# Four transformer layers, then routed experts and sixteen-head causal attention

A Trainium2 kernel in raw Bass, and a series of changes to it. Each change is traced through the code, then its result is given.

The kernel processes two batches of 1024 tokens of width 128 with one hand-written instruction stream per engine, ordered against each other by named semaphores whose thresholds count work items. The tensor engine fills two PSUM banks `vecb` for the vector engine and two two-bank `actb` for ScalarE. Each counts its reads in `vec_read` or `act_read`, and fills are counted in `vec_full` or `act_full`. In each of the four layers, attention runs over eight groups of four heads: `pass_a` feeds the row maxima, `pass_b` computes shifted scores, ScalarE exponentiates them into the three slots of `prob`, and `pv` accumulates into `ctxb` two slots later. GpSimd supplies norm scales, bias rows and staged values in `vst`; afterwards come the MoE turns and a loop over sixteen 64-wide heads.

## The inputs

The reference program's inputs, by name, type and shape:

~~~text
L0_attn_x: float32 [2, 1024, 128]
L0_attn_Wq: float32 [4, 128, 128]
L0_attn_bq: float32 [4, 128]
L0_attn_Wk: float32 [4, 128, 128]
L0_attn_bk: float32 [4, 128]
L0_attn_Wv: float32 [4, 128, 128]
L0_attn_bv: float32 [4, 128]
L0_attn_Wo: float32 [4, 128, 128]
L0_attn_bo: float32 [4, 128]
L0_attn_u_bias: float32 [4, 16, 8]
L0_attn_W1: float32 [4, 512, 128]
L0_attn_b1: float32 [4, 512]
L0_attn_W2: float32 [4, 128, 512]
L0_attn_b2: float32 [4, 128]
L0_attn_ln1_w: float32 [4, 128]
L0_attn_ln1_b: float32 [4, 128]
L0_attn_ln2_w: float32 [4, 128]
L0_attn_ln2_b: float32 [4, 128]
L0_ffn_W: float32 [128, 128]
L0_ffn_b: float32 [128]
L0_ffn_lora_down: float32 [4, 100]
L0_ffn_lora_up: float32 [50, 4]
L0_ffn_down_aux: float32 [100, 128]
L0_ffn_up_aux: float32 [128, 50]
L1_attn_wq: float32 [16, 64, 128]
L1_attn_wk: float32 [16, 64, 128]
L1_attn_wv: float32 [16, 64, 128]
L1_attn_wo: float32 [128, 1024]
L1_ffn_gate_w: float32 [8, 128]
L1_ffn_wg: float32 [8, 128, 176]
L1_ffn_wu: float32 [8, 128, 176]
L1_ffn_wd: float32 [8, 176, 128]
L1_ffn_swg: float32 [128, 352]
L1_ffn_swu: float32 [128, 352]
L1_ffn_swd: float32 [352, 128]
~~~

## The kernel

This version passes the check below. Parts that the changes do not touch are left out, as marked.

~~~python
from contextlib import ExitStack
import numpy as np
import concourse.bass as bass
from concourse import mybir
F32 = mybir.dt.float32
BF16 = mybir.dt.bfloat16
ALU = mybir.AluOpType
ACT = mybir.ActivationFunctionType
AX_X = mybir.AxisListType.X
P = 128
NB, S, D = 2, 1024, 128
T = NB * S
NT = T // P
CH = 512
NC = T // CH
TPC = CH // P
LAYERS, H0, HD0, FF = 4, 16, 8, 512
GH = 4
NG = NB * H0 // GH
GPB = NG // NB
NF = FF // P
TERMS = [(0, 0), (0, 1), (0, 2), (1, 0), (1, 1), (2, 0)]
HALF = len(TERMS) * HD0
KROWS = 2 * HALF
KMAX = KROWS + 2
SB_ = S // P
SCALE0 = HD0 ** -0.5
NEG = -1.0e30
H1, HD1 = 16, 64
SCALE1 = HD1 ** -0.5
NE, INTER, SHARED = 8, 176, 352
HID = NE * INTER + SHARED
NHC = -(-HID // P)
LORA_R, LORA_D, LORA_U = 4, 100, 50
WQ, WQS, WK, WV, WO = range(5)
VC = ["bq", "bqs", "u", "us", "bk", "ln1w", "ln1b", "ln2w", "ln2b", "b1_0", "b1_1", "b1_2", "b1_3"]
COL = {n: i for i, n in enumerate(VC)}
NVC = len(VC)
VB = {"bv": 0, "bo": 1, "b2": 2}
SB_ = S // P
STEPS = [(c, jb, max(c * CH, jb * P), (c + 1) * CH - max(c * CH, jb * P))
         for c in range(S // CH) for jb in range((c + 1) * TPC)]
NS = len(STEPS)
DIAG = [jb * P >= c * CH for c, jb, _, _ in STEPS]
C_END = [max(s for s in range(NS) if STEPS[s][0] == c) for c in range(S // CH)]
ATILES = [(ib, k0, min((ib + 1) * P - k0, CH), (ib + 1) * P - k0 <= CH)
          for ib in range(SB_) for k0 in range(0, (ib + 1) * P, CH)]
LAG = 2
SLOTS = NS + LAG
A_LIST = [(r, *a) for a in ATILES for r in range(GH)]
NA = len(A_LIST)
A_PER = 4
T_SLOT = [C_END[0] + LAG + 2, SLOTS - 1]
M_SLOT = -(-NA // A_PER) - 1
def group_items(last):
    out = []
    for slot in range(SLOTS):
        if not last:
            out += [(slot, "A", i) for i in range(slot * A_PER, min((slot + 1) * A_PER, NA))]
            if slot == M_SLOT:
                out.append((slot, "M", 0))
        out += [(slot, "T", c) for c in range(S // CH) if T_SLOT[c] == slot]
    return out
V_LN, V_PROJ, V_A = NC, 3 * NC, NA + 1
V_GROUP = V_A + S // CH
V_ATT = V_A + (NG - 1) * V_GROUP + S // CH
V_LAYER = V_LN + V_PROJ + V_ATT + 4 * NC
V_START = 2 * NC + 3
V_G0 = V_LN + V_PROJ + V_A
V_POST = V_LN + V_PROJ + V_ATT
A_K, A_B, A_G = NC // 2, NS * GH // 2, 2 * NF
A_LAYER = A_K + NG * A_B + A_G
USES = [len(range(u, NG, 3)) for u in range(3)]
# ... lines 74 to 80 left out
OUT_W = D + 1
OUT_SPLIT = [list(range(NB * TPC))[i:i + CH // OUT_W] for i in range(0, NB * TPC, CH // OUT_W)]
O_SLOT = [C_END[0] + LAG1 + 2, SLOTS1 - 1]
M1_SLOT = A1_FIRST - 1 + -(-NA1 // A1_PER)
V_TILES = CH // HD1
V1_PROJ = NC + NT // V_TILES
def head_items(last):
    out = []
    for slot in range(SLOTS1):
        if not last:
            if slot < A1_FIRST:
                out += [(slot, "P", i) for i in range(2 * slot, min(2 * slot + 2, V1_PROJ))]
            else:
                n = (slot - A1_FIRST) * A1_PER
                out += [(slot, "A", i) for i in range(n, min(n + A1_PER, NA1))]
            if slot == M1_SLOT:
                out.append((slot, "M", 0))
        out += [(slot, "O", (c, k)) for c in range(S // CH) if O_SLOT[c] == slot for k in range(len(OUT_SPLIT))]
    return out
V_R = V_START + LAYERS * V_LAYER
V_MOE = V_R + NC + 1 + NC
MOE_J = 2 * NC
MOE_TURNS = NHC // 2
MOE_V = 2 * MOE_J
V_H = V_MOE + MOE_TURNS * MOE_V
V_H0 = V_H + V1_PROJ + NA1 + 1
V1_HEAD = len(head_items(False))
A_MOE = LAYERS * A_LAYER
A_H = A_MOE + MOE_TURNS * MOE_J
# ... lines 110 to 112 left out
assert len(group_items(False)) == V_GROUP and V_LAYER % 2 == 0 and A_LAYER % 2 == 0
def at(items, kind, which):
    return [i for i, (_, k, w) in enumerate(items) if (k, w) == (kind, which)][0]
def m_item(g):
    return V_G0 - 1 if g == 0 else V_G0 + (g - 1) * V_GROUP + at(group_items(False), "M", 0)
def t_item(g, c):
    return V_G0 + g * V_GROUP + at(group_items(g == NG - 1), "T", c)
N_ROUTE = 24
def down_at(j):
    return 2 * j + 2 if j < MOE_J - 1 else 2 * MOE_J - 1
def up_at(j):
    return max(2 * j - 1, 0)
def build(nc, x_d, wa_d, w1_d, w2_d, vc_d, vb_d, wt_d, fb_d, ld_d, da_d, lu_d, ua_d, rot_d, pos_d,
          qkv1_d, wo1_d, gate_d, moe_d, out_d):
    q_scr = nc.dram_tensor("q_scr", [NB, H0, KROWS, S], BF16, kind="Internal").ap()
    k_scr = nc.dram_tensor("k_scr", [NB, H0, HALF, S], BF16, kind="Internal").ap()
    p_scr = nc.dram_tensor("p_scr", [3, HD0, S], BF16, kind="Internal").ap()
    with ExitStack() as ctx:
        def sb(name, shape, dt=F32):
            return ctx.enter_context(nc.sbuf_tensor(name, shape, dt))
        def sem(name):
            return ctx.enter_context(nc.semaphore(name))
        vecb = [ctx.enter_context(nc.psum_tensor(f"vecb{i}", [P, CH], F32)) for i in range(2)]
        actb = [ctx.enter_context(nc.psum_tensor(f"actb{i}", [P, 2, CH], F32)) for i in range(2)]
        ctxb = ctx.enter_context(nc.psum_tensor("ctxb", [P, 2, CH], F32))
# ... lines 138 to 175 left out
        qst = big[:, 0:3 * GH * S // 2].bitcast(BF16).rearrange("p (u h t) -> p u h t", u=3, h=GH)
        prob = pbuf[:, :].rearrange("p (u h t) -> p u h t", u=3, h=GH)
        pparts = pbuf[:, :].bitcast(BF16).rearrange("p (x k t) -> p x k t", x=2, k=3)
        parts = {"k": kp[:, :, :], "q": pparts[:, 0], "r": pparts[:, 1]}
        whole = {"k": kf, "q": qf, "r": rf}
        mw = vst[:, :, :, :, :].rearrange("p u a b c -> p (u a b c)")[:, 0:2 * 4 * P].rearrange("p (u d) -> p u d", u=2)
        wT = hid[0:NE + 1, 3, :]
        moeb = pbuf[:, 0:6 * CH].rearrange("p (x u t) -> p x u t", x=3, u=2)
        prob1 = pbuf[:, :].rearrange("p (u b t) -> p u b t", u=P1BUF, b=NB)
        osb1 = att[:, :, :].rearrange("p t d -> p (t d)").rearrange("p (c b t) -> p c b t", c=2, b=NB)
        wof = wa[:, :, :].rearrange("p a d -> p (a d)")[:, 0:2 * OUT_W].rearrange("p (u d) -> p u d", u=2)
        vh = [vtok[:, :, :], xn[:, :, :]]
        wr = kst[:, :, :, :].rearrange("p u h t -> p (u h t)").bitcast(F32)[:, 0:14 * NT * NE]\
            .rearrange("p (k t e) -> p k t e", k=14, t=NT)
        names = {}
        def s(name):
            if name not in names:
                names[name] = sem(name)
            return names[name]
        def vec_read(idx):
            return idx + 3
        act_read = vec_read
        def alone(eng, name):
            eng.sem_inc(s(name), 1)
        block = ctx.enter_context(nc.Block())
        UNITS = [(b, w) for b in range(NB) for w in ("k", "q", "r")]
        NU = len(UNITS)
        SCR = NB * 3 * len(TERMS)
        POS_DMAS = 1 + 3 * GH * len(TERMS)
        @block.sync
        def _(sp):
            def load(dst, src, name):
                sp.dma_start(dst, src).then_inc(s(name), 16)
# ... lines 209 to 226 left out
            def stack_load(g):
                u, (b, hg) = g % 3, divmod(g, GPB)
                hs = slice(hg * GH, (hg + 1) * GH)
                load(qst[0:KROWS, u], q_scr[b, hs].rearrange("h r t -> r h t"), f"stack_in{u}")
                load(kst[HALF:KROWS, u], k_scr[b, hs].rearrange("h r t -> r h t"), f"stack_in{u}")
# ... lines 232 to 264 left out
            def head_weights(hd, par):
                load(w1[:, par * 3 * HD1:(par + 1) * 3 * HD1], qkv1_d[hd], f"head_in{par}")
                load(wof[0:HD1 + 1, par, :], wo1_d[hd], f"head_in{par}")
            def max_row(hd, par, m_idx):
                sp.wait_ge(s("vec_read"), vec_read(m_idx))
                load(hid[HD1:HD1 + 1, 2 * par, :].rearrange("p (i t) -> p i t", t=P), nm1[:, :], "maxrow1_in")
# ... lines 271 to 286 left out
        def _(pool):
# ... lines 288 to 305 left out
            def ln_rstd(n, eps):
                pool.wait_ge(s("ln_aggr"), NT * (n + 1))
                alone(pool, "pool_seen")
                pool.tensor_scalar(vare[:, :], mv[:, :, 1], eps, None, ALU.add).then_inc(s("ln_eps"), 1)
                pool.wait_ge(s("ln_eps"), n + 1)
                pool.tensor_tensor(rstd[:, :], vare[:, :], half[:, :], ALU.pow).then_inc(s("ln_rstd"), 1)
# ... lines 312 to 318 left out
            with pool.Fori(0, LAYERS) as l:
# ... lines 320 to 333 left out
                def add_row(which, n_ln):
                    pool.wait_ge(s("ln_xn"), NT * (n_ln + 1))
                    row = vb[:, which:which + 1, :].to_broadcast([P, NT, D])
                    pool.tensor_tensor(h[:, :, :], h[:, :, :], row, ALU.add).then_inc(s("bias_added"), 1)
                def stage_v(g):
                    b, hg = divmod(g, GPB)
                    pool.wait_ge(s("prob_read"), 3 + (l * NG + max(g - 1, 0)) * NS)
                    alone(pool, "pool_seen")
                    src = vtok[:, b * SB_:(b + 1) * SB_, hg * GH * HD0:(hg + 1) * GH * HD0]
                    pool.tensor_copy(vst[:, g % 2, :, :, 0:HD0],
                                     src.rearrange("p t (h d) -> p t h d", h=GH)).then_inc(s("vst_ready"), 1)
                pool.wait_ge(s("vec_read"), vec_read(V_START + l * V_LAYER + V_LN + V_PROJ - 1))
                for g in range(2):
                    stage_v(g)
                pool.wait_ge(s("weights_in"), 80 * (l + 1))
                add_row(VB["bo"], 1 + 2 * l)
                for g in range(2, NG):
                    stage_v(g)
                ln_rstd(2 + 2 * l, 1e-6)
                add_row(VB["b2"], 2 + 2 * l)
            ln_rstd(1 + 2 * LAYERS, 1e-5)
        @block.scalar
        def _(act):
            act.sem_inc(s("act_read"), 2)
            act.sem_inc(s("ctx_read"), 2)
            act.wait_ge(s("pos_in"), 16)
            act.activation(kp[0:HD0, 0, 0:S], kf[0:HD0, 0:S], ACT.Copy).then_inc(s("pos_part1"), 1)
            act.wait_ge(s("pos_remainder"), 1)
            act.activation(kp[0:HD0, 1, 0:S], kf[0:HD0, 0:S], ACT.Copy).then_inc(s("pos_part2"), 1)
            act.wait_ge(s("pos_out"), 16)
            with act.Fori(0, LAYERS) as l:
# ... lines 365 to 367 left out
                for b in range(NB):
                    act.wait_ge(s("act_full"), base + b + 1)
                    act.activation(kf[:, b * S:(b + 1) * S], actb[b % 2][:, :, :].rearrange("p a t -> p (a t)"),
                                   ACT.Identity, bias=vc[:, COL["bk"]:COL["bk"] + 1]).then_inc(s("act_read"), 1)
                for n in range(NU + 1):
                    if n < NU:
                        b, w = UNITS[n]
                        col = slice(b * S, (b + 1) * S)
                        if w == "k":
                            act.wait_ge(s("act_read"), act_read(base + b))
                        else:
                            act.wait_ge(s("vec_read"), vec_read(vbase + V_LN + (b + 1) * NC - 1))
# ... lines 380 to 386 left out
                    def evacuate(c):
                        act.wait_ge(s("prob_read"), 3 + (l * NG + g) * NS + C_END[c] + 1)
                        if g:
                            act.wait_ge(s("vec_full"), vbase + t_item(g - 1, c) + 1)
                        act.activation(osb[:, c, :], ctxb[:, c, :], ACT.Copy).then_inc(s("ctx_read"), 1)
# ... lines 392 to 410 left out
            with act.Fori(0, MOE_TURNS) as i:
                for j in range(MOE_J):
                    act.wait_ge(s("act_full"), A_MOE + i * MOE_J + j + 1)
                    act.activation(moeb[:, 0, j % 2, :], actb[j % 2][:, 0, :], ACT.Silu).then_inc(s("silu"), 1)
                    act.activation(moeb[:, 1, j % 2, :], actb[j % 2][:, 1, :], ACT.Copy).then_inc(s("act_read"), 1)
            def head(hd, last):
                items = head_items(last)
                for st, (c, jb, i0, w) in enumerate(STEPS):
                    k = hd * NS + st
                    act.wait_ge(s("act_full"), A_H + k + 1)
                    act.wait_ge(s("prob_read"), PV0 + k - P1BUF + 1)
                    act.activation(prob1[:, st % P1BUF, :, 0:w], actb[st % 2][:, :, 0:w], ACT.Exp,
                                   scale=SCALE1).then_inc(s("act_read"), 1)
                    if st == C_END[0] + LAG1:
                        evacuate1(hd, 0)
                evacuate1(hd, 1)
            def evacuate1(hd, c):
                act.wait_ge(s("prob_read"), PV0 + hd * NS + C_END[c] + 1)
                o_at = at(head_items(False), "O", (c, len(OUT_SPLIT) - 1))
                act.wait_ge(s("vec_full"), V_H0 + (hd - 1) * V1_HEAD + o_at + 1)
                act.activation(osb1[0:HD1 + 1, c, :, :], ctxb[0:HD1 + 1, :, :], ACT.Copy).then_inc(s("ctx_read"), 1)
            with act.Fori(0, H1) as hd:
                head(hd, False)
        @block.tensor
        def _(pe):
            pe.sem_inc(s("prob_read"), 3)
            pe.wait_ge(s("ident_set"), 3)
            def vec_bank(idx, par):
                pe.wait_ge(s("vec_read"), idx + 1)
                return vecb[par % 2]
            def transposes(idx, par, src, c, n_ln):
                pe.wait_ge(s("ln_xn"), NT * n_ln + TPC * (c + 1))
                bank = vec_bank(idx, par)
                for j in range(TPC):
                    mm = pe.transpose(bank[:, j * P:(j + 1) * P], src[:, c * TPC + j, :], ident[:, :])
                mm.then_inc(s("vec_full"), 1)
            def add_mask(scores):
                return pe.matmul(scores, identb[:, :], bmask[:, :], start=False, stop=True)
# ... lines 449 to 453 left out
            pe.matmul(bank[0:LORA_R, 0:D], lws[0:LORA_D, 0:LORA_R], lw[0:LORA_D, 0, :], start=True,
                      stop=True).then_inc(s("vec_full"), 1)
            bank = vec_bank(k + 1, k + 1)
            pe.wait_ge(s("vec_read"), vec_read(k))
            pe.matmul(bank[0:LORA_U, 0:D], lws[0:LORA_R, LORA_R:LORA_R + LORA_U], lw[0:LORA_R, 1, :], start=True,
                      stop=True).then_inc(s("vec_full"), 1)
            bank = vec_bank(k + 2, k + 2)
            pe.wait_ge(s("vec_read"), vec_read(k + 1))
# ... lines 462 to 474 left out
            with pe.Fori(0, LAYERS) as l:
                vbase = V_START + l * V_LAYER
                abase = l * A_LAYER
                def vbank(k):
                    return vec_bank(vbase + k, V_START + k)
                def dense(k, w, c):
                    bank = vbank(k)
                    pe.matmul(bank[:, :], w, xnT[:, c * CH:(c + 1) * CH], start=True,
                              stop=True).then_inc(s("vec_full"), 1)
# ... lines 484 to 498 left out
                for c in range(NC):
                    bank = vbank(V_LN + 2 * NC + c)
                    for j in range(TPC):
                        t = c * TPC + j
                        mm = pe.matmul(bank[:, j * P:(j + 1) * P], xnT[:, t * P:(t + 1) * P], wa[:, WV, :],
                                       start=True, stop=True)
                    mm.then_inc(s("vec_full"), 1)
                def pass_a(g, k, i):
                    r, ib, k0, w, _ = A_LIST[i]
                    if i == 0:
                        pe.wait_ge(s(f"stack_in{g % 3}"), 32 * (l * USES[g % 3] + g // 3 + 1))
                    bank = vbank(k)
                    pe.matmul(bank[:, 0:w], qst[0:KROWS, g % 3, r, ib * P:(ib + 1) * P],
                              kst[0:KROWS, g % 3, r, k0:k0 + w], start=True, stop=True).then_inc(s("vec_full"), 1)
                def maxima(g, k):
                    bank = vbank(k)
                    pe.wait_ge(s("max_ready"), l * NG + g + 1)
                    pe.transpose(bank[0:GH * SB_, 0:P], mxa[:, :, :].rearrange("p h i -> p (h i)"),
                                 ident[:, :]).then_inc(s("vec_full"), 1)
                def pass_b(g, st, pr):
                    c, jb, i0, w = STEPS[st]
                    if st == 0 and pr == 0:
                        pe.wait_ge(s("maxrow_in"), 32 * (l * NG + g + 1))
                    if True:
                        k = A_K + g * A_B + st * (GH // 2) + pr
                        pe.wait_ge(s("act_read"), abase + k + 1)
                        for x in range(2):
                            r = 2 * pr + x
                            mm = pe.matmul(actb[k % 2][:, x, 0:w], kst[0:KMAX, g % 3, r, jb * P:(jb + 1) * P],
                                           qst[0:KMAX, g % 3, r, i0:i0 + w], start=True, stop=not DIAG[st])
                            if DIAG[st]:
                                mm = add_mask(actb[k % 2][:, x, 0:P])
                        mm.then_inc(s("act_full"), 1)
                def pv(g, st):
                    c, jb, i0, w = STEPS[st]
                    if st == 0:
                        pe.wait_ge(s("vst_ready"), l * NG + g + 1)
                    if jb == 0:
                        pe.wait_ge(s("ctx_read"), (l * NG + g) * (S // CH) + c + 1)
                    pe.wait_ge(s("act_read"), act_read(abase + A_K + g * A_B + 2 * st + 1))
                    for r in range(GH):
                        mm = pe.matmul(ctxb[32 * r:32 * r + 32, c, i0 - c * CH:CH], vst[:, g % 2, jb, r, :],
                                       prob[:, (g * NS + st) % 3, r, 0:w], start=(jb == 0), stop=(st == C_END[c]))
                    mm.then_inc(s("prob_read"), 1)
                def turn(g, k, c):
                    bank = vbank(k)
                    pe.wait_ge(s("ctx_read"), 2 + (l * NG + g) * (S // CH) + c + 1)
                    for j in range(TPC):
                        mm = pe.transpose(bank[:, j * P:(j + 1) * P], osb[:, c, j * P:(j + 1) * P], ident[:, :])
                    mm.then_inc(s("vec_full"), 1)
                for i in range(NA):
                    pass_a(0, V_LN + V_PROJ + i, i)
                maxima(0, V_LN + V_PROJ + NA)
                for g in range(NG):
                    items = group_items(g == NG - 1)
                    for slot in range(SLOTS):
                        vec = [(k, kind, x) for k, (sl, kind, x) in enumerate(items) if sl == slot]
                        def vec_item(n):
                            for k, kind, x in vec[n:n + 1]:
                                k += V_G0 + g * V_GROUP
                                if kind == "A":
                                    pass_a(g + 1, k, x)
                                if kind == "M":
                                    maxima(g + 1, k)
                                if kind == "T":
                                    turn(g, k, x)
                        last_turn = bool(vec) and vec[-1][1:] == ("T", 1)
                        for pr in range(GH // 2):
                            if slot < NS:
                                pass_b(g, slot, pr)
                            vec_item(pr) if not (last_turn and pr == len(vec) - 1) else None
                        early = min(GH // 2, len(vec) - last_turn)
                        if not last_turn:
                            vec_item(2)
                        if slot >= LAG:
                            pv(g, slot - LAG)
                        for n in range(early + (not last_turn), len(vec)):
                            vec_item(n)
                for c in range(NC):
                    k = V_POST + c
                    bank = vbank(k)
                    if c == 0:
                        pe.wait_ge(s("vec_read"), vec_read(vbase + V_POST - 1))
                    for j in range(TPC):
                        mm = pe.transpose(bank[:, j * P:(j + 1) * P], att[:, c * TPC + j, :], ident[:, :])
                    mm.then_inc(s("vec_full"), 1)
                for c in range(NC):
                    k = V_POST + NC + c
                    bank = vbank(k)
                    pe.wait_ge(s("vec_read"), vec_read(vbase + V_POST + c))
                    for j in range(TPC):
                        t = c * TPC + j
                        mm = pe.matmul(bank[:, j * P:(j + 1) * P], xnT[:, t * P:(t + 1) * P], wa[:, WO, :],
                                       start=True, stop=True)
                    mm.then_inc(s("vec_full"), 1)
                for c in range(NC):
                    k = V_POST + 2 * NC + c
# ... lines 596 to 625 left out
            for c in range(NC):
                idx = V_R + NC + 1 + c
                bank = vec_bank(idx, idx)
                for j in range(TPC):
                    mm = pe.transpose(bank[0:NE + 1, j * P:(j + 1) * P], wt9[:, c * TPC + j, :], ident[:, :])
                mm.then_inc(s("vec_full"), 1)
            pe.wait_ge(s("vec_read"), vec_read(V_MOE - 1))
            with pe.Fori(0, MOE_TURNS) as i:
                def down(j):
                    u, c = divmod(j, NC)
                    k = down_at(j)
                    bank = vec_bank(V_MOE + i * MOE_V + k, V_MOE + k)
                    pe.wait_ge(s("vec_read"), vec_read(V_MOE + i * MOE_V + up_at(j)))
                    for x in range(TPC):
                        mm = pe.matmul(bank[:, x * P:(x + 1) * P], moeb[:, 2, j % 2, x * P:(x + 1) * P],
                                       mw[:, u, 2 * P:3 * P], start=True, stop=True)
                    mm.then_inc(s("vec_full"), 1)
                for j in range(MOE_J):
                    u, c = divmod(j, NC)
                    if c == 0:
                        pe.wait_ge(s(f"moe_in{u}"), 16 * (i + 1))
                    tokens = xnT[:, c * CH:(c + 1) * CH]
                    pe.wait_ge(s("act_read"), A_MOE + i * MOE_J + j + 1)
                    pe.matmul(actb[j % 2][:, 0, :], mw[:, u, 0:P], tokens, start=True, stop=True)
                    pe.matmul(actb[j % 2][:, 1, :], mw[0:NE + 1, u, 3 * P:4 * P], wT[:, c * CH:(c + 1) * CH],
                              start=True, stop=True).then_inc(s("act_full"), 1)
                    k = up_at(j)
                    bank = vec_bank(V_MOE + i * MOE_V + k, V_MOE + k)
                    pe.matmul(bank[:, :], mw[:, u, P:2 * P], tokens, start=True, stop=True)\
                        .then_inc(s("vec_full"), 1)
                    if j:
                        down(j - 1)
                down(MOE_J - 1)
            def project(idx, par_v, par, hd, n):
                wt = w1[:, par * 3 * HD1:(par + 1) * 3 * HD1]
                if n == 0:
                    pe.wait_ge(s(f"head_in{par}"), 32 * (hd_turn(hd) + 1))
                bank = vec_bank(idx, par_v)
                if n < NC:
                    mm = pe.matmul(bank[:, :], wt[:, 0:2 * HD1], xnT[:, n * CH:(n + 1) * CH], start=True, stop=True)
                else:
                    for j in range(V_TILES):
                        t = (n - NC) * V_TILES + j
                        mm = pe.matmul(bank[:, j * HD1:(j + 1) * HD1], xnT[:, t * P:(t + 1) * P],
                                       wt[:, 2 * HD1:3 * HD1], start=True, stop=True)
                mm.then_inc(s("vec_full"), 1)
            def hd_turn(hd):
                return hd
            def pass_a1(idx, par_v, par, i, proj_done):
                b, ib, k0, w, _ = A1_LIST[i]
                bank = vec_bank(idx, par_v)
                if i == 0:
                    pe.wait_ge(s("vec_read"), proj_done)
                pe.matmul(bank[:, 0:w], hid[0:HD1, 2 * par, b * S + ib * P:b * S + (ib + 1) * P],
                          hid[0:HD1, 2 * par + 1, b * S + k0:b * S + k0 + w], start=True,
                          stop=True).then_inc(s("vec_full"), 1)
            def maxima1(idx, par_v, hd):
                bank = vec_bank(idx, par_v)
                pe.wait_ge(s("max1_ready"), hd + 1)
                pe.transpose(bank[0:NB * SB_, 0:P], mxa[:, 0:2, :].rearrange("p b i -> p (b i)"),
                             ident[:, :]).then_inc(s("vec_full"), 1)
            pe.wait_ge(s("ones1_set"), 3)
            for n in range(V1_PROJ):
                project(V_H + n, V_H + n, 0, 0, n)
            for i in range(NA1):
                k = V_H + V1_PROJ + i
                pass_a1(k, k, 0, i, vec_read(V_H + V1_PROJ - 1))
            maxima1(V_H0 - 1, V_H0 - 1, 0)
            def head(hd, turn_, par, last):
                base, items = V_H0 + hd * V1_HEAD, head_items(last)
                pbase = V_H0 + par * V1_HEAD
                for slot in range(SLOTS1):
                    if slot < NS:
                        c, jb, i0, w = STEPS[slot]
                        if slot == 0:
                            pe.wait_ge(s("maxrow1_in"), 16 * (hd + 1))
                        pe.wait_ge(s("act_read"), A_H + hd * NS + slot + 1)
                        for b in range(NB):
                            mm = pe.matmul(actb[slot % 2][:, b, 0:w],
                                           hid[0:HD1 + 1, 2 * par + 1, b * S + jb * P:b * S + (jb + 1) * P],
                                           hid[0:HD1 + 1, 2 * par, b * S + i0:b * S + i0 + w],
                                           start=True, stop=not DIAG[slot])
                            if DIAG[slot]:
                                mm = add_mask(actb[slot % 2][:, b, 0:P])
                        mm.then_inc(s("act_full"), 1)
                    late = []
                    for k, (sl, kind, x) in enumerate(items):
                        if sl != slot:
                            continue
                        if kind == "P":
                            project(base + k, pbase + k, 1 - par, turn_ + par, x)
                        if kind == "A":
                            pass_a1(base + k, pbase + k, 1 - par, x, vec_read(base + V1_PROJ - 1))
                        if kind == "M":
                            maxima1(base + k, pbase + k, hd + 1)
                        if kind == "O":
                            if x[0] == 0:
                                project_out(base + k, pbase + k, hd, par, x)
                            else:
                                late.append((k, x))
                    if slot >= LAG1:
                        st = slot - LAG1
                        c, jb, i0, w = STEPS[st]
                        if jb == 0:
                            pe.wait_ge(s("ctx_read"), CX0 + hd * 2 + c)
                        pe.wait_ge(s("act_read"), act_read(A_H + hd * NS + st))
                        for b in range(NB):
                            mm = pe.matmul(ctxb[0:HD1 + 1, b, i0 - c * CH:CH], vh[par][:, b * SB_ + jb, 0:HD1 + 1],
                                           prob1[:, st % P1BUF, b, 0:w], start=(jb == 0), stop=(st == C_END[c]))
                        mm.then_inc(s("prob_read"), 1)
                    for k, x in late:
                        project_out(base + k, pbase + k, hd, par, x)
            def project_out(idx, par_v, hd, par, x):
                c, part = x
                bank = vec_bank(idx, par_v)
                pe.wait_ge(s("ctx_read"), CX0 + hd * 2 + c + 1)
                for j, n in enumerate(OUT_SPLIT[part]):
                    b, ti = divmod(n, TPC)
                    mm = pe.matmul(bank[:, j * OUT_W:(j + 1) * OUT_W], osb1[0:HD1 + 1, c, b, ti * P:(ti + 1) * P],
                                   wof[0:HD1 + 1, par, :], start=True, stop=True)
                mm.then_inc(s("vec_full"), 1)
            with pe.Fori(0, H1 // 2 - 1) as i:
                for u in range(2):
# ... lines 749 to 752 left out
        def _(dve):
            dve.sem_inc(s("vec_read"), 2)
            dve.memset(kst[KROWS:KMAX, :, :, :].rearrange("p u h t -> p (u h t)"), 1.0).then_inc(s("ones_set"), 1)
            def full(idx):
                dve.wait_ge(s("vec_full"), idx + 1)
            def own(idx):
                dve.wait_ge(s("vec_read"), idx + 2)
            def layer_norm(n, src, dst):
                if not isinstance(n, int) or n:
                    dve.wait_ge(s("ln_xn"), NT * n)
                for t in range(NT):
                    dve.bn_stats(stats[:, t, :], src[:, t, :]).then_inc(s("ln_stat"), 1)
                dve.wait_ge(s("ln_stat"), NT * (n + 1))
                alone(dve, "dve_seen")
                for t in range(NT):
                    dve.bn_aggr(mv[:, t, :], stats[:, t, :]).then_inc(s("ln_aggr"), 1)
                dve.wait_ge(s("ln_rstd"), n + 1)
                for t in range(NT):
                    dve.tensor_scalar(dst[:, t, :], src[:, t, :], mv[:, t, 0:1], rstd[:, t:t + 1],
                                      ALU.subtract, ALU.mult).then_inc(s("ln_xn"), 1)
            dve.wait_ge(s("x_in"), 16)
            layer_norm(0, h, h)
            for c in range(NC):
                full(c)
                dve.tensor_copy(xnT[:, c * CH:(c + 1) * CH], vecb[c % 2][:, :]).then_inc(s("vec_read"), 1)
            k = NC
            full(k)
            dve.tensor_copy(lw[0:LORA_R, 1, :], vecb[k % 2][0:LORA_R, 0:D]).then_inc(s("vec_read"), 1)
            full(k + 1)
            dve.tensor_copy(lw[0:LORA_U, 2, :], vecb[(k + 1) % 2][0:LORA_U, 0:D]).then_inc(s("vec_read"), 1)
            full(k + 2)
            dve.wait_ge(s("lora_in"), 96)
            dve.tensor_tensor(lw[:, 0, :], vecb[k % 2][:, 0:D], w2[:, 0, :], ALU.add).then_inc(s("vec_read"), 1)
            dve.wait_ge(s("res_in"), 16)
            dve.tensor_tensor(res[:, :, :], res[:, :, :], vb[:, 0:1, :].to_broadcast([P, NT, D]),
# ... lines 788 to 793 left out
                dve.tensor_tensor(part, vecb[idx % 2][:, :].rearrange("p (t d) -> p t d", t=TPC), part,
                                  ALU.add).then_inc(s("vec_read"), 1)
            dve.wait_ge(s("rot_in"), 16)
            dve.wait_ge(s("amask_set"), 1)
            def row_max(bank, out, w, diagonal, last):
                if diagonal:
                    alone(dve, "dve_seen")
                    return dve.tensor_tensor_reduce(bank[:, 0:w], bank[:, 0:w], amask[:, CH - w:CH], 1.0, NEG,
                                                    ALU.add, ALU.max, out)
                return dve.tensor_reduce(out, bank[:, 0:w], AX_X, ALU.max)
            with dve.Fori(0, LAYERS) as l:
                vbase = V_START + l * V_LAYER
                def bank_of(k):
                    return vecb[(V_START + k) % 2]
                def affine(k, c, w, b):
                    full(vbase + k)
                    dve.tensor_scalar(xnT[:, c * CH:(c + 1) * CH], bank_of(k)[:, :], vc[:, COL[w]:COL[w] + 1],
                                      vc[:, COL[b]:COL[b] + 1], ALU.mult, ALU.add).then_inc(s("vec_read"), 1)
# ... lines 812 to 842 left out
                def maximum(k, i):
                    r, ib, k0, w, diagonal = A_LIST[i]
                    full(vbase + k)
                    out = mxa[:, r, ib:ib + 1] if diagonal else mxb[:, r, ib - TPC:ib - TPC + 1]
                    row_max(bank_of(k), out, w, diagonal, False).then_inc(s("vec_read"), 1)
                def combine(g, k):
                    own(vbase + k)
                    dve.tensor_tensor(mxa[:, :, TPC:SB_], mxa[:, :, TPC:SB_], mxb[:, :, :],
                                      ALU.max).then_inc(s("max_ready"), 1)
                def negate(g, k):
                    full(vbase + k)
                    if g:
                        dve.wait_ge(s("maxrow_in"), 32 * (l * NG + g))
                    rows = bank_of(k)[0:GH * SB_, 0:P]
                    dve.tensor_scalar(nm[:, 0, :], rows, -1.0, None, ALU.mult).then_inc(s("nm_high"), 1)
                    dve.wait_ge(s("nm_high"), l * NG + g + 1)
                    dve.scalar_tensor_tensor(out=nm[:, 1, :], in0=rows, scalar=-1.0, in1=nm[:, 0, :],
                                             op0=ALU.mult, op1=ALU.subtract).then_inc(s("vec_read"), 1)
# ... lines 861 to 890 left out
                def add_to_h(k, c):
                    full(vbase + k)
                    part = h[:, c * TPC:(c + 1) * TPC, :]
                    dve.tensor_tensor(part, bank_of(k)[:, :].rearrange("p (t d) -> p t d", t=TPC), part,
                                      ALU.add).then_inc(s("vec_read"), 1)
# ... lines 896 to 913 left out
            def route(ins):
                n_route[0] += 1
                ins.then_inc(s("route"), 1)
                dve.wait_ge(s("route"), n_route[0])
# ... lines 918 to 920 left out
            def one(i):
                return wr[:, 7 + i // NE, :, i % NE]
            def wide(x):
                return x.unsqueeze(2).to_broadcast([P, NT, NE])
# ... lines 925 to 938 left out
            def first_of(sel, vals, mval):
                route(dve.tensor_tensor(sel, vals, wide(mval), ALU.is_equal))
                route(dve.tensor_tensor(key, sel, rank, ALU.mult))
                route(dve.tensor_reduce(km, key, AX_X, ALU.max))
                route(dve.tensor_tensor(sel, key, wide(km), ALU.is_equal))
# ... lines 944 to 948 left out
            route(dve.tensor_scalar(ds, ds, 1e-20, None, ALU.add))
            route(dve.reciprocal(rd, ds))
            route(dve.tensor_tensor(sel1, sel1, sel2, ALU.add))
            route(dve.tensor_tensor(e, e, wide(rd), ALU.mult))
            route(dve.tensor_tensor(wt9[:, :, 0:NE], e, sel1, ALU.mult))
            route(dve.memset(wt9[:, :, NE:NE + 1], 1.0))
            assert n_route[0] == N_ROUTE, n_route[0]
            for c in range(NC):
                idx = V_R + NC + 1 + c
                full(idx)
                dve.tensor_copy(wT[:, c * CH:(c + 1) * CH], vecb[idx % 2][0:NE + 1, :]).then_inc(s("vec_read"), 1)
            with dve.Fori(0, MOE_TURNS) as i:
                def add_down(j):
                    c = j % NC
                    k = down_at(j)
                    full(V_MOE + i * MOE_V + k)
                    part = res[:, c * TPC:(c + 1) * TPC, :]
                    own(V_MOE + i * MOE_V + k - 1)
                    dve.tensor_tensor(part, vecb[(V_MOE + k) % 2][:, :].rearrange("p (t d) -> p t d", t=TPC), part,
                                      ALU.add).then_inc(s("vec_read"), 1)
                for j in range(MOE_J):
                    k = up_at(j)
                    full(V_MOE + i * MOE_V + k)
                    dve.wait_ge(s("act_read"), act_read(A_MOE + i * MOE_J + j))
                    hb = moeb[:, 2, j % 2, :]
                    dve.tensor_tensor(hb, moeb[:, 0, j % 2, :], vecb[(V_MOE + k) % 2][:, :],
# ... lines 975 to 977 left out
                    if j:
                        add_down(j - 1)
                add_down(MOE_J - 1)
            own(V_H)
            for par in range(2):
                dve.memset(vh[par][:, :, HD1:HD1 + 1], 1.0).then_inc(s("ones1_set"), 1)
            dve.memset(hid[HD1:HD1 + 1, 1:4:2, :], 1.0).then_inc(s("ones1_set"), 1)
            def project(idx, par_v, par, n):
                full(idx)
                bank = vecb[par_v % 2]
                if n < NC:
                    col = slice(n * CH, (n + 1) * CH)
                    dve.tensor_copy(hid[0:HD1, 2 * par, col], bank[0:HD1, :])
                    dve.tensor_copy(hid[0:HD1, 2 * par + 1, col], bank[HD1:2 * HD1, :]).then_inc(s("vec_read"), 1)
                else:
                    t = (n - NC) * V_TILES
                    dve.tensor_copy(vh[par][:, t:t + V_TILES, 0:HD1],
                                    bank[:, :].rearrange("p (t d) -> p t d", d=HD1)).then_inc(s("vec_read"), 1)
            def maximum1(idx, par_v, i):
                b, ib, k0, w, diagonal = A1_LIST[i]
                full(idx)
                out = mxa[:, b, ib:ib + 1] if diagonal else mxb[:, b, ib - TPC:ib - TPC + 1]
                row_max(vecb[par_v % 2], out, w, diagonal, False).then_inc(s("vec_read"), 1)
            def negate1(idx, par_v, hd, first):
                own(idx)
                dve.tensor_tensor(mxa[:, 0:NB, TPC:SB_], mxa[:, 0:NB, TPC:SB_], mxb[:, 0:NB, :],
                                  ALU.max).then_inc(s("max1_ready"), 1)
                full(idx)
                if not first:
                    dve.wait_ge(s("maxrow1_in"), 16 * hd)
                dve.tensor_scalar(nm1[:, :], vecb[par_v % 2][0:NB * SB_, 0:P], -1.0, None,
                                  ALU.mult).then_inc(s("vec_read"), 1)
# ... lines 1010 to 1029 left out
            def head(hd, par, last):
                base = V_H0 + hd * V1_HEAD
                pbase = V_H0 + par * V1_HEAD
                for k, (_, kind, x) in enumerate(head_items(last)):
                    if kind == "P":
                        project(base + k, pbase + k, 1 - par, x)
                    if kind == "A":
                        maximum1(base + k, pbase + k, x)
                    if kind == "M":
                        negate1(base + k, pbase + k, hd + 1, False)
                    if kind == "O":
                        output(base + k, pbase + k, hd, x)
# ... lines 1042 to 1046 left out
def _rotations():
    m = HD0 // 2
    inv = (1.0 / 10000.0 ** (np.arange(0, HD0, 2, dtype=np.float32) / np.float32(HD0))).astype(np.float32)
    angle = inv.astype(np.float64)[:, None] * np.arange(S)[None, :]
    sin, cos = np.sin(angle), np.cos(angle)
    queries = np.stack([np.concatenate([sin, sin]), np.concatenate([cos, -cos])], 1)
    queries = np.tile(queries, (P // HD0, 1, 1))
    assert m * 2 == HD0
    return queries.astype(np.float32), np.concatenate([cos, sin]).astype(np.float32)
def kernel(**inputs):
# ... lines 1057 to 1060 left out
    def turned(name):
        return np.transpose(a["L0_attn_" + name], (0, 2, 1))
# ... lines 1063 to 1069 left out
    def experts(w, shared):
        out = np.zeros((D, NHC * P), np.float32)
        out[:, :NE * INTER] = np.transpose(w, (1, 0, 2)).reshape(D, NE * INTER)
        out[:, NE * INTER:HID] = shared
        return out.reshape(D, NHC, P).transpose(1, 0, 2)
# ... lines 1075 to 1111 left out
    for name, array in arrays.items():
        array = np.ascontiguousarray(array)
        feeds[f"in_{name}"] = array
        args.append(nc.dram_tensor(f"in_{name}", array.shape, mybir.dt.from_np(array.dtype),
                                   kind="ExternalInput").ap())
    args.append(nc.dram_tensor("out", [T, D], F32, kind="ExternalOutput").ap())
# ... lines 1118 to 1121 left out
~~~

## The check

Each version is built for the chip and then run in the instruction-level simulator with its race detector on. The run must end, and the outputs must be finite and agree with the reference within bounds. A version can fail by a data race (a PSUM bank conflict among them), a semaphore race, a deadlock, NaN or inf, wrong values, a read of memory that it has not written, or a refusal by the build. The simulator fills memory that was never written with NaN and refuses most reads of bytes that still belong to an earlier tile.

## Change 1, to the kernel above

~~~diff
--- before.py
+++ after.py
@@ -27,6 +27,7 @@
 SCALE0 = HD0 ** -0.5
 NEG = -1.0e30
 H1, HD1 = 16, 64
+KFULL = 96
 SCALE1 = HD1 ** -0.5
 NE, INTER, SHARED = 8, 176, 352
 HID = NE * INTER + SHARED
@@ -117,7 +118,7 @@
     return V_G0 - 1 if g == 0 else V_G0 + (g - 1) * V_GROUP + at(group_items(False), "M", 0)
 def t_item(g, c):
     return V_G0 + g * V_GROUP + at(group_items(g == NG - 1), "T", c)
-N_ROUTE = 24
+N_ROUTE = 25
 def down_at(j):
     return 2 * j + 2 if j < MOE_J - 1 else 2 * MOE_J - 1
 def up_at(j):
@@ -179,7 +180,7 @@
         parts = {"k": kp[:, :, :], "q": pparts[:, 0], "r": pparts[:, 1]}
         whole = {"k": kf, "q": qf, "r": rf}
         mw = vst[:, :, :, :, :].rearrange("p u a b c -> p (u a b c)")[:, 0:2 * 4 * P].rearrange("p (u d) -> p u d", u=2)
-        wT = hid[0:NE + 1, 3, :]
+        wT = hid[0:KFULL, 3, :]
         moeb = pbuf[:, 0:6 * CH].rearrange("p (x u t) -> p x u t", x=3, u=2)
         prob1 = pbuf[:, :].rearrange("p (u b t) -> p u b t", u=P1BUF, b=NB)
         osb1 = att[:, :, :].rearrange("p t d -> p (t d)").rearrange("p (c b t) -> p c b t", c=2, b=NB)
@@ -352,6 +353,12 @@
                 ln_rstd(2 + 2 * l, 1e-6)
                 add_row(VB["b2"], 2 + 2 * l)
             ln_rstd(1 + 2 * LAYERS, 1e-5)
+            pool.wait_ge(s("zeros1_set"), 4)
+            with pool.Fori(0, H1 // 2) as i:
+                for u in range(2):
+                    pool.wait_ge(s("act_full"), A_H + (2 * i + u) * NS)
+                    alone(pool, "pool_seen")
+                    pool.memset(hid[HD1:HD1 + 1, 2 * (1 - u), :], 0.0).then_inc(s("maxrow1_zero"), 1)
         @block.scalar
         def _(act):
             act.sem_inc(s("act_read"), 2)
@@ -647,7 +654,7 @@
                     tokens = xnT[:, c * CH:(c + 1) * CH]
                     pe.wait_ge(s("act_read"), A_MOE + i * MOE_J + j + 1)
                     pe.matmul(actb[j % 2][:, 0, :], mw[:, u, 0:P], tokens, start=True, stop=True)
-                    pe.matmul(actb[j % 2][:, 1, :], mw[0:NE + 1, u, 3 * P:4 * P], wT[:, c * CH:(c + 1) * CH],
+                    pe.matmul(actb[j % 2][:, 1, :], mw[0:KFULL, u, 3 * P:4 * P], wT[:, c * CH:(c + 1) * CH],
                               start=True, stop=True).then_inc(s("act_full"), 1)
                     k = up_at(j)
                     bank = vec_bank(V_MOE + i * MOE_V + k, V_MOE + k)
@@ -671,13 +678,15 @@
                 mm.then_inc(s("vec_full"), 1)
             def hd_turn(hd):
                 return hd
-            def pass_a1(idx, par_v, par, i, proj_done):
+            def pass_a1(idx, par_v, par, i, proj_done, zeroed):
                 b, ib, k0, w, _ = A1_LIST[i]
                 bank = vec_bank(idx, par_v)
                 if i == 0:
                     pe.wait_ge(s("vec_read"), proj_done)
-                pe.matmul(bank[:, 0:w], hid[0:HD1, 2 * par, b * S + ib * P:b * S + (ib + 1) * P],
-                          hid[0:HD1, 2 * par + 1, b * S + k0:b * S + k0 + w], start=True,
+                    if zeroed is not None:
+                        pe.wait_ge(s("maxrow1_zero"), zeroed)
+                pe.matmul(bank[:, 0:w], hid[0:KFULL, 2 * par, b * S + ib * P:b * S + (ib + 1) * P],
+                          hid[0:KFULL, 2 * par + 1, b * S + k0:b * S + k0 + w], start=True,
                           stop=True).then_inc(s("vec_full"), 1)
             def maxima1(idx, par_v, hd):
                 bank = vec_bank(idx, par_v)
@@ -689,7 +698,7 @@
                 project(V_H + n, V_H + n, 0, 0, n)
             for i in range(NA1):
                 k = V_H + V1_PROJ + i
-                pass_a1(k, k, 0, i, vec_read(V_H + V1_PROJ - 1))
+                pass_a1(k, k, 0, i, vec_read(V_H + V1_PROJ - 1), None)
             maxima1(V_H0 - 1, V_H0 - 1, 0)
             def head(hd, turn_, par, last):
                 base, items = V_H0 + hd * V1_HEAD, head_items(last)
@@ -702,8 +711,8 @@
                         pe.wait_ge(s("act_read"), A_H + hd * NS + slot + 1)
                         for b in range(NB):
                             mm = pe.matmul(actb[slot % 2][:, b, 0:w],
-                                           hid[0:HD1 + 1, 2 * par + 1, b * S + jb * P:b * S + (jb + 1) * P],
-                                           hid[0:HD1 + 1, 2 * par, b * S + i0:b * S + i0 + w],
+                                           hid[0:KFULL, 2 * par + 1, b * S + jb * P:b * S + (jb + 1) * P],
+                                           hid[0:KFULL, 2 * par, b * S + i0:b * S + i0 + w],
                                            start=True, stop=not DIAG[slot])
                             if DIAG[slot]:
                                 mm = add_mask(actb[slot % 2][:, b, 0:P])
@@ -715,7 +724,7 @@
                         if kind == "P":
                             project(base + k, pbase + k, 1 - par, turn_ + par, x)
                         if kind == "A":
-                            pass_a1(base + k, pbase + k, 1 - par, x, vec_read(base + V1_PROJ - 1))
+                            pass_a1(base + k, pbase + k, 1 - par, x, vec_read(base + V1_PROJ - 1), hd + 1)
                         if kind == "M":
                             maxima1(base + k, pbase + k, hd + 1)
                         if kind == "O":
@@ -952,11 +961,12 @@
             route(dve.tensor_tensor(e, e, wide(rd), ALU.mult))
             route(dve.tensor_tensor(wt9[:, :, 0:NE], e, sel1, ALU.mult))
             route(dve.memset(wt9[:, :, NE:NE + 1], 1.0))
+            route(dve.memset(wT, 0.0))
             assert n_route[0] == N_ROUTE, n_route[0]
             for c in range(NC):
                 idx = V_R + NC + 1 + c
                 full(idx)
-                dve.tensor_copy(wT[:, c * CH:(c + 1) * CH], vecb[idx % 2][0:NE + 1, :]).then_inc(s("vec_read"), 1)
+                dve.tensor_copy(wT[0:NE + 1, c * CH:(c + 1) * CH], vecb[idx % 2][0:NE + 1, :]).then_inc(s("vec_read"), 1)
             with dve.Fori(0, MOE_TURNS) as i:
                 def add_down(j):
                     c = j % NC
@@ -981,6 +991,9 @@
             own(V_H)
             for par in range(2):
                 dve.memset(vh[par][:, :, HD1:HD1 + 1], 1.0).then_inc(s("ones1_set"), 1)
+            for par in range(4):
+                dve.memset(hid[HD1:KFULL, par, :], 0.0).then_inc(s("zeros1_set"), 1)
+            dve.wait_ge(s("zeros1_set"), 4)
             dve.memset(hid[HD1:HD1 + 1, 1:4:2, :], 1.0).then_inc(s("ones1_set"), 1)
             def project(idx, par_v, par, n):
                 full(idx)
~~~

The change widens the MoE gate-weight, `pass_a1` and score matmuls to `KFULL` rows and adds memsets that zero the extra rows. Two things are to be checked: whether rows `NE + 1` to `KFULL` of the slice of `mw` read with `wT` hold finite written values, and whether each `maxrow1_zero` memset falls after the row's last reader and before the next `pass_a1` and `max_row`.

`mw` is a view of the first 2 * 4 * 128 = 1024 columns of `vst`. `pv` reads `vst[:, g % 2, jb, r, :]` on 128 partitions over 2 * 8 * 4 blocks of 32 columns, and the kernel above passes, so every element under `mw` is written with finite data before the MoE; a `moe_in` transfer only replaces it with host data. `route(dve.memset(wT, 0.0))` clears 96 rows, and the copies after its wait refill rows 0 to 8. Rows 9 to 95 therefore add finite weight times zero.

The vector engine issues the third `ones1_set` increment only after `zeros1_set` reaches 4, and the tensor engine awaits it, so head 0 meets a zero row 64 in slot 0. In turn hd, GpSimd waits for `act_full` at A_H + 12 * hd. The Trainium skill (TensorE) says matmuls complete in program order, so head hd - 1 has finished reading slot 2 * (1 - u), which is then cleared. `pass_a1` for head hd + 1 awaits `maxrow1_zero` hd + 1, that same clear. `max_row` waits for `vec_read(m_idx)`, the maxima item behind those matmuls, so its DMA follows both.

Verdict: it passes the check.

Result: the version passed the check.

## Change 2, to the kernel above

This one passes the check and is taken as given; some later changes start from it.

~~~diff
--- before.py
+++ after.py
@@ -434,7 +434,7 @@
         @block.tensor
         def _(pe):
             pe.sem_inc(s("prob_read"), 3)
-            pe.wait_ge(s("ident_set"), 3)
+            pe.wait_ge(s("ident_set"), 1)
             def vec_bank(idx, par):
                 pe.wait_ge(s("vec_read"), idx + 1)
                 return vecb[par % 2]
@@ -515,11 +515,11 @@
                     pe.wait_ge(s("max_ready"), l * NG + g + 1)
                     pe.transpose(bank[0:GH * SB_, 0:P], mxa[:, :, :].rearrange("p h i -> p (h i)"),
                                  ident[:, :]).then_inc(s("vec_full"), 1)
-                def pass_b(g, st, pr):
+                def pass_b(g, st):
                     c, jb, i0, w = STEPS[st]
-                    if st == 0 and pr == 0:
+                    if st == 0:
                         pe.wait_ge(s("maxrow_in"), 32 * (l * NG + g + 1))
-                    if True:
+                    for pr in range(GH // 2):
                         k = A_K + g * A_B + st * (GH // 2) + pr
                         pe.wait_ge(s("act_read"), abase + k + 1)
                         for x in range(2):
@@ -552,28 +552,21 @@
                 for g in range(NG):
                     items = group_items(g == NG - 1)
                     for slot in range(SLOTS):
-                        vec = [(k, kind, x) for k, (sl, kind, x) in enumerate(items) if sl == slot]
-                        def vec_item(n):
-                            for k, kind, x in vec[n:n + 1]:
-                                k += V_G0 + g * V_GROUP
-                                if kind == "A":
-                                    pass_a(g + 1, k, x)
-                                if kind == "M":
-                                    maxima(g + 1, k)
-                                if kind == "T":
-                                    turn(g, k, x)
-                        last_turn = bool(vec) and vec[-1][1:] == ("T", 1)
-                        for pr in range(GH // 2):
-                            if slot < NS:
-                                pass_b(g, slot, pr)
-                            vec_item(pr) if not (last_turn and pr == len(vec) - 1) else None
-                        early = min(GH // 2, len(vec) - last_turn)
-                        if not last_turn:
-                            vec_item(2)
+                        mine = [(k, kind, x) for k, (sl, kind, x) in enumerate(items) if sl == slot]
+                        if slot < NS:
+                            pass_b(g, slot)
+                        for k, kind, x in mine:
+                            if kind == "A":
+                                pass_a(g + 1, V_G0 + g * V_GROUP + k, x)
+                            if kind == "M":
+                                maxima(g + 1, V_G0 + g * V_GROUP + k)
+                            if kind == "T" and x == 0:
+                                turn(g, V_G0 + g * V_GROUP + k, x)
                         if slot >= LAG:
                             pv(g, slot - LAG)
-                        for n in range(early + (not last_turn), len(vec)):
-                            vec_item(n)
+                        for k, kind, x in mine:
+                            if kind == "T" and x == 1:
+                                turn(g, V_G0 + g * V_GROUP + k, x)
                 for c in range(NC):
                     k = V_POST + c
                     bank = vbank(k)
~~~

## Change 3, on top of change 2

~~~diff
--- before.py
+++ after.py
@@ -347,8 +347,17 @@
                     stage_v(g)
                 pool.wait_ge(s("weights_in"), 80 * (l + 1))
                 add_row(VB["bo"], 1 + 2 * l)
-                for g in range(2, NG):
-                    stage_v(g)
+                for g in range(NG):
+                    for st in range(NS):
+                        if DIAG[st]:
+                            pool.wait_ge(s("act_read"), act_read(l * A_LAYER + A_K + g * A_B + 2 * st + 1))
+                            alone(pool, "pool_seen")
+                            blk = prob[:, (g * NS + st) % 3, :, 0:P]
+                            pool.affine_select(out=blk, in_=blk, compare_op=ALU.is_ge, fill=0.0, base=0,
+                                               pattern=[[0, GH], [1, P]], channel_multiplier=-1)\
+                                .then_inc(s("prob_masked"), 1)
+                        if st == C_END[0] + 2 and g >= 1 and g + 1 < NG:
+                            stage_v(g + 1)
                 ln_rstd(2 + 2 * l, 1e-6)
                 add_row(VB["b2"], 2 + 2 * l)
             ln_rstd(1 + 2 * LAYERS, 1e-5)
@@ -434,7 +443,7 @@
         @block.tensor
         def _(pe):
             pe.sem_inc(s("prob_read"), 3)
-            pe.wait_ge(s("ident_set"), 1)
+            pe.wait_ge(s("ident_set"), 3)
             def vec_bank(idx, par):
                 pe.wait_ge(s("vec_read"), idx + 1)
                 return vecb[par % 2]
~~~

The change has GpSimd apply `affine_select` to the diagonal blocks of `prob`, moves later `stage_v` calls into that loop, and restores the `ident_set` wait to three. Two things are to be checked: whether `pv` reads each diagonal block of `prob` in a fixed order against the `affine_select` write, and whether `stage_v(g + 1)` always signals `vst_ready` without a circular wait.

In layer 0, group 0, step 0 is diagonal and its block is slot 0 of `prob`, a view of `pbuf`. `act_read` starts at 2, the two `kf` evacuations make it 4, and the two halves of the step make it 6. GpSimd waits for `act_read(A_K + 1)` = 2 + 1 + 3 = 6 and then rewrites the block in place. `pv(0, 0)` waits for `vst_ready` 1, `ctx_read` 1 and the same 6. `vst_ready` reaches 1 at `stage_v(0)`, which GpSimd issues before any select. The select signals `prob_masked`, which none of these three waits names. One count thus releases both the rewrite and the read, and the first matmul of `pv`, with r = 0, reads `pbuf` in no fixed order against the GpSimd write.

`C_END[0] + 2` is 5 and NG is 8, so the calls at g = 1 to 6 stage groups 2 to 7. `stage_v(g + 1)` waits for `prob_read` through group g - 1 and stands behind selects of steps 0 to 3 of group g. None of that work needs the staged values of group g + 1, so no circle closes. The unordered read of `pbuf` remains.

Verdict: it fails with a data race.

Result: the version failed with a data race.

~~~text
RaceCondition: Single-core race (core 0)
READ(pbuf) without proper synchronization with prior op WRITE(pbuf) which is Pool instruction #38, but this READ is only synchronized with Pool instructions through #35.
Prior Instruction I-531 :  PL TensorScalarAffineSelect out=[dt.float32@pbuf_set:[[6144, 128], [512, 4], [1, 128]]] in=[R[Pool_zero], dt.float32@pbuf_set:[[6144, 128], [512, 4], [1, 128]]] base=0 pattern=[[0, 4], [1, 128]] channel_multiplier=-1 compare_op=AluOpType.is_ge fill_value=nan  update:S[prob_masked]++1
Current Instruction I-2865 :  PE Matmult wait:S[act_read]>=R[PE_tmp_2805] out=[dt.float32@ctxb_set:[[1024, 32], [1, 512]]] in=[dt.float32@pbuf_set:[[6144, 128], [1, 512]], dt.float32@vst_set:[[2048, 128], [1, 32]]] start_tensor_calc=True stop_tensor_calc=False tile_size=(128, 32) tile_position=(0, 0) 
~~~

## Change 4, on top of change 2

This one passes the check and is taken as given; a later change starts from it.

~~~diff
--- before.py
+++ after.py
@@ -42,6 +42,7 @@
          for c in range(S // CH) for jb in range((c + 1) * TPC)]
 NS = len(STEPS)
 DIAG = [jb * P >= c * CH for c, jb, _, _ in STEPS]
+ND = sum(DIAG)
 C_END = [max(s for s in range(NS) if STEPS[s][0] == c) for c in range(S // CH)]
 ATILES = [(ib, k0, min((ib + 1) * P - k0, CH), (ib + 1) * P - k0 <= CH)
           for ib in range(SB_) for k0 in range(0, (ib + 1) * P, CH)]
@@ -434,7 +435,7 @@
         @block.tensor
         def _(pe):
             pe.sem_inc(s("prob_read"), 3)
-            pe.wait_ge(s("ident_set"), 1)
+            pe.wait_ge(s("ident_set"), 3)
             def vec_bank(idx, par):
                 pe.wait_ge(s("vec_read"), idx + 1)
                 return vecb[par % 2]
~~~

## Change 5, on top of change 4

~~~diff
--- before.py
+++ after.py
@@ -42,7 +42,6 @@
          for c in range(S // CH) for jb in range((c + 1) * TPC)]
 NS = len(STEPS)
 DIAG = [jb * P >= c * CH for c, jb, _, _ in STEPS]
-ND = sum(DIAG)
 C_END = [max(s for s in range(NS) if STEPS[s][0] == c) for c in range(S // CH)]
 ATILES = [(ib, k0, min((ib + 1) * P - k0, CH), (ib + 1) * P - k0 <= CH)
           for ib in range(SB_) for k0 in range(0, (ib + 1) * P, CH)]
@@ -757,7 +756,7 @@
                 for t in range(NT):
                     dve.bn_stats(stats[:, t, :], src[:, t, :]).then_inc(s("ln_stat"), 1)
                 dve.wait_ge(s("ln_stat"), NT * (n + 1))
-                alone(dve, "dve_seen")
+                alone(dve, "ln_stat")
                 for t in range(NT):
                     dve.bn_aggr(mv[:, t, :], stats[:, t, :]).then_inc(s("ln_aggr"), 1)
                 dve.wait_ge(s("ln_rstd"), n + 1)
@@ -791,7 +790,7 @@
             dve.wait_ge(s("amask_set"), 1)
             def row_max(bank, out, w, diagonal, last):
                 if diagonal:
-                    alone(dve, "dve_seen")
+                    alone(dve, "vec_full")
                     return dve.tensor_tensor_reduce(bank[:, 0:w], bank[:, 0:w], amask[:, CH - w:CH], 1.0, NEG,
                                                     ALU.add, ALU.max, out)
                 return dve.tensor_reduce(out, bank[:, 0:w], AX_X, ALU.max)
~~~

The change removes the constant `ND` and makes the `alone` calls in `layer_norm` and `row_max` increment `ln_stat` and `vec_full` instead of `dve_seen`. Two things are to be checked: whether each `ln_stat` threshold of `NT * (n + 1)` still means that all `bn_stats` of that norm are done, and whether each `vec_full` threshold still means that the tensor engine has filled the awaited bank.

Each `layer_norm` issues 16 `bn_stats`, each adding one to `ln_stat`, and then waits for `NT * (n + 1)`. In norm 0 that wait is 16, and `alone(dve, "ln_stat")` then makes the count 17. Norm 1 waits for 32, and 17 + 15 is 32, so `bn_stats` for t = 15 need not have finished. `bn_aggr` for t = 15 reads `stats[:, 15, :]` with no completed wait on that write: a race on `stats`. The Trainium skill (VectorE) says one intervening DVE op removes the stale same-engine read, and fifteen `bn_aggr` stand between, so this read breaks the check's rule rather than the chip's data.

`full(idx)` waits for `vec_full` at idx + 1, a count of tensor engine fills. A diagonal `row_max` now adds one itself. `A_LIST[0]` has ib = 0 and w = 128 and is diagonal, so the next `full` can pass before its bank is filled. This second fault would harm a chip, but the `pass_a` items start at V_LN + V_PROJ, behind the transposes of norm 1's output, so the race on `stats` is met first.

Verdict: it fails with a data race.

Result: the version failed with a data race.

~~~text
RaceCondition: Single-core race (core 0)
READ(stats) without proper synchronization with prior op WRITE(stats) which is DVE instruction #77, but this READ is only synchronized with DVE instructions through #76.
Prior Instruction I-7419 : DVE BNStats out=[dt.float32@stats_set+90:[[96, 128], [1, 6]]] in=[dt.float32@h_set+1920:[[2048, 128], [1, 128]]]  update:S[ln_stat]++1
Current Instruction I-7441 : DVE BNStatsAggregate out=[dt.float32@mv_set+30:[[32, 128], [1, 2]]] in=[dt.float32@stats_set+90:[[96, 128], [1, 6]]]  update:S[ln_aggr]++1
~~~

## Change 6, on top of change 1

~~~diff
--- before.py
+++ after.py
@@ -711,8 +711,8 @@
                         pe.wait_ge(s("act_read"), A_H + hd * NS + slot + 1)
                         for b in range(NB):
                             mm = pe.matmul(actb[slot % 2][:, b, 0:w],
-                                           hid[0:KFULL, 2 * par + 1, b * S + jb * P:b * S + (jb + 1) * P],
-                                           hid[0:KFULL, 2 * par, b * S + i0:b * S + i0 + w],
+                                           hid[0:HD1 + 1, 2 * par + 1, b * S + jb * P:b * S + (jb + 1) * P],
+                                           hid[0:HD1 + 1, 2 * par, b * S + i0:b * S + i0 + w],
                                            start=True, stop=not DIAG[slot])
                             if DIAG[slot]:
                                 mm = add_mask(actb[slot % 2][:, b, 0:P])
~~~

The change narrows the score matmul in the tensor engine's `head` from `KFULL` rows of `hid` to `HD1 + 1`, leaving `pass_a1` at `KFULL`. Two things are to be checked: whether rows `HD1 + 1` to `KFULL` of `hid` contribute nothing to the scores, and whether row `HD1` holds the `max_row` values during the score matmuls and zeros during `pass_a1`.

The score needs 64 products of the head's two projections and one of row 64, where the negated maximum meets a row of ones. `hid[0:HD1 + 1, ...]` holds exactly those 65 rows. `dve.memset(hid[HD1:KFULL, par, :], 0.0)` clears rows 64 to 95 of all four slots, and afterwards `project` writes rows 0 to 63 while the ones, `max_row` and the GpSimd clear each write row 64 alone. The 31 dropped rows multiply zero by zero, so the scores keep their sums, and the 96-row `pass_a1` still reads zeros there.

Head hd waits for `maxrow1_in` 16 * (hd + 1) before its first score, so row 64 of slot 2 * par holds its maxima. The increment still sits on each step's last matmul, so 12 steps still bring `act_full` to A_H + 12 * (hd + 1). GpSimd's turn hd + 1 waits for that count and clears the row. `pass_a1` for head hd + 2 awaits `maxrow1_zero` hd + 2, that clear. The next `max_row` into this slot waits for `vec_read(m_idx)`, the maxima item behind those matmuls.

Verdict: it passes the check.

Result: the version passed the check.
